# A change to a kernel

A Trainium2 kernel in raw Bass. Each change is traced through the code before it is run; then its result is given, and at the end why.

## The inputs

From the reference program:

~~~python
kernel_name = 'mk_conv_preact_d4_conv_nchw256_r4_035449'
~~~

The reference program's inputs, by name, type and shape:

~~~text
x: float32 [16, 64, 16, 16]
L0_conv_conv_w: float32 [68, 64]
L0_conv_conv_b: float32 [68]
L0_conv_fw3: float32 [64, 1, 3, 3]
L0_conv_fw5: float32 [64, 1, 5, 5]
L0_conv_fw7: float32 [64, 1, 7, 7]
L0_conv_key_w: float32 [1, 64]
L0_conv_key_b: float32 [1]
L0_conv_v1_w: float32 [4, 64]
L0_conv_v1_b: float32 [4]
L0_conv_ln_w: float32 [4]
L0_conv_ln_b: float32 [4]
L0_conv_v2_w: float32 [64, 4]
L0_conv_v2_b: float32 [64]
L1_conv_dw_w: float32 [64, 1, 3, 3]
L1_conv_dw_b: float32 [64]
L1_conv_om_w: float32 [216, 64]
L1_conv_om_b: float32 [216]
L1_conv_vp_w: float32 [64, 64]
L1_conv_vp_b: float32 [64]
L1_conv_op_w: float32 [64, 64]
L3_conv_alpha: float32 [64, 1, 1]
L3_conv_weight: float32 [64, 64, 3, 3]
~~~

## The kernel

This version passes the check below. Parts that the changes do not touch are left out, as marked.

~~~python
from contextlib import ExitStack
import concourse.bass as bass
from concourse import mybir
F32 = mybir.dt.float32
F16 = mybir.dt.float16
BF16 = mybir.dt.bfloat16
I32 = mybir.dt.int32
ALU = mybir.AluOpType
ACT = mybir.ActivationFunctionType
AX = mybir.AxisListType
B, C, HW, PX = 16, 64, 16, 256
P = 128
# ... lines 13 to 17 left out
NODE_BLOCKS = 32
REACH = 16
ARENA = 34816
SPLIT = 256.0
GN_EPS = 1e-5
SX_V1, SX_V2B, SX_DWB, SX_KEY, SX_N = 0, 32, 40, 48, 56
def bass_preact_convs(nc, x, toep3, toep5, toep7, toepd, pw0, pw1, pw2, bias_n, small_x, key_b,
# ... lines 25 to 29 left out
    with ctx:
        def sb(name, cols, dt=F32):
            return ctx.enter_context(nc.sbuf_tensor(name, [P, cols], dt))[:, :]
        def view(t, col, dims, p0=0, n=P):
            row = t.ap[0][0]
            return bass.AP(t.tensor, t.offset + p0 * row + col, [[row, n]] + [list(d) for d in dims])
# ... lines 36 to 38 left out
        def sem(name):
            if name not in sems:
                sems[name] = ctx.enter_context(nc.semaphore(name))
            return sems[name]
        xs = sb("xs", FULL)
        ident = sb("ident", P)
# ... lines 45 to 75 left out
        def cut(lo, n):
            assert lo + n <= ARENA
            return arena[:, lo:lo + n]
# ... lines 79 to 118 left out
        XT, xx = cut(4096, 2048), cut(6144, 2048)
        sq = cut(8192, 2048)
# ... lines 121 to 123 left out
        HH = cut(16384, 3072).bitcast(F16)
        MM = cut(19456, 3072).bitcast(F16)
        colacc = cut(22528, 48 * P)
        E = [cut(28672, 2048), cut(30720, 2048), cut(32768, 2048), cut(6144, 2048)]
        x2R = omN[0]
        xh2 = dN
        n2, rs = small[:, 0:32], small[:, 32:64]
        rowsum, row16, Ssum, dexp = small[:, 64:96], small[:, 96:128], small[:, 128:160], small[:, 160:192]
        rsS, simii = small[:, 192:224], small[:, 224:256]
        colsum = small[:, 300:332]
# ... lines 134 to 136 left out
        apad = cut(8192, 1296).bitcast(BF16)
        yout = cut(10240, 2048)
        pstat = small[:, 256:272]
        pavg = small[:, 272:288]
        pvar = small[:, 288:296]
        ps = ctx.enter_context(nc.psum_tensor("ps", [P, 4096], F32))[:, :]
        def bank(b, n=512):
            return ps[:, b * 512:b * 512 + n]
        def turned(q, which):
            return bank((3 * q + which) % 8).bitcast(F16)
        free_turned = [[("HHMM", 1)], [("HM", 1)], [("HHMM", 2)], [("HHMM", 3)]]
# ... lines 148 to 160 left out
        def slow_vector(dve):
# ... lines 162 to 164 left out
            for d in range(3):
                px = view(omX, (2 * TAPS + d) * PX, [(3 * PX, 3), (1, PX)])
                dve.tensor_scalar(px, px, xcol[:, 0:1], float(d - 1), ALU.add, ALU.add)
                py = view(omX, 3 * d * PX, [(PX, 3), (1, PX)])
                dve.scalar_tensor_tensor(out=py, in0=py, scalar=float(d - 1), in1=view(ytile, 0, [(0, 3), (1, PX)]),
                                         op0=ALU.add, op1=ALU.add)
# ... lines 171 to 177 left out
            with dve.Fori(0, HW) as r:
# ... lines 179 to 182 left out
                dve.tensor_scalar(hxS, hxS, 1.0, 0.0, ALU.add, ALU.max)
                dve.tensor_scalar(wrapped, xprime, float(HW - 1), -float(HW), ALU.is_ge, ALU.mult)
                settle()
                dve.scalar_tensor_tensor(out=xprime, in0=xprime, scalar=1.0, in1=wrapped, op0=ALU.add, op1=ALU.add)
                with dve.Fori(0, HW) as s:
# ... lines 188 to 194 left out
                    dve.tensor_scalar(hyS, hyS, 1.0, 0.0, ALU.add, ALU.max)
# ... lines 196 to 200 left out
                    dve.tensor_reduce(A[:, 0:PX], view(prS, 0, [(1, PX), (PX, TAPS)]), AX.X, ALU.add)
# ... lines 202 to 206 left out
                    dve.tensor_tensor(out=acc, in0=acc, in1=term, op=ALU.add)
# ... lines 208 to 210 left out
                for rows in range(2):
                    dve.tensor_copy(view(Vd, rows * PX, [(2 * PX, 8), (1, PX)]), view(ps, 0, [(PX, 8), (1, PX)]))
# ... lines 213 to 215 left out
            dve.tensor_copy(ps[:, 0:FULL], acc).then_inc(sem("window_sum"), 1)
        def slow_tensor(pe):
            with pe.Fori(0, HW) as r:
# ... lines 219 to 234 left out
        def _(sp):
            for c4 in range(C4):
                sp.dma_start(quad(xs, c4), nat(x, c4)).then_inc(sem("x_in"), 16)
            sp.dma_start(sN, dram(bias_n, 0, [(13, 32), (0, 4), (1, 13)])).then_inc(sem("bias_in"), 16)
            sp.wait_ge(sem("wt3_zero"), 1)
            toeplitz(sp, wt3, toep3, 3, "wt3_in")
            sp.wait_ge(sem("wt5_zero"), 1)
            toeplitz(sp, wt5, toep5, 5, "wt5_in")
            sp.wait_ge(sem("wt7_zero"), 1)
            toeplitz(sp, wt7, toep7, 7, "wt7_in")
            sp.wait_ge(sem("wtd_zero"), 1)
            toeplitz(sp, wtd, toepd, 3, "wtd_in")
            sp.dma_start(alphaT[:, :], dram(alpha, 0, [(0, 2), (1, 64)])).then_inc(sem("l3_in"), 16)
            if upto < 2:
                sp.wait_ge(sem("wtd_in"), 128)
                sp.wait_ge(sem("l3_in"), 16)
                sp.wait_ge(sem("raw12_in"), 32)
                return
            for b in (0, 1, 3, 4):
                s = b - 2
                sp.wait_ge(sem("v0_ready"), 4)
                sp.wait_ge(sem("vsh_zero"), 5)
                lo, n = max(0, -s), P - abs(s)
                sp.dma_start(view(vsh[b], 0, [(1, 2560)], lo, n),
                             view(vsh[2], 0, [(1, 2560)], lo + s, n)).then_inc(sem("vsh_in"), 16)
            sp.wait_ge(sem("l3_in"), 16)
            if upto < 3:
                return
            sp.wait_ge(sem("x2_ready"), 4)
            for c4 in range(C4):
                sp.dma_start(nat(scratch_x2, c4), quad(xs, c4)).then_inc(sem("x2_out"), 16)
            sp.wait_ge(sem("x2_out"), 64)
# ... lines 267 to 272 stand in the diff
            sp.wait_ge(sem("wraw_zero"), 1)
# ... lines 274 to 285 stand in the diff
        @block.gpsimd
        def _(pool):
            done = [0]
            def link(ins):
                ins.then_inc(sem("pool_step"), 1)
                done[0] += 1
                pool.wait_ge(sem("pool_step"), done[0])
            def diagonal(t, col, dims, pattern, base, mult, fill):
                v = view(t, col, dims)
                link(pool.affine_select(out=v, in_=v, compare_op=ALU.not_equal, fill=fill, base=base,
                                        pattern=pattern, channel_multiplier=mult))
            link(pool.memset(ident, 0.0))
            v = ident
            pool.affine_select(out=v, in_=v, compare_op=ALU.not_equal, fill=1.0, base=0,
                               pattern=[[-1, P]], channel_multiplier=1).then_inc(sem("ident_ready"), 1)
            pool.memset(wt5, 0.0).then_inc(sem("wt5_zero"), 1)
            pool.memset(wt7, 0.0).then_inc(sem("wt7_zero"), 1)
            pool.iota(iota_x, pattern=[[1, HW]], base=0, channel_multiplier=0,
                      allow_small_or_imprecise_dtypes=True).then_inc(sem("iota_ready"), 1)
            for t, w, value in ((mean256, 16, 1.0 / 256), (pair_mean, 2, 0.5)):
                link(pool.memset(t, value))
                v = view(t, 0, [(w, P // w), (1, w)])
                link(pool.affine_select(out=v, in_=v, compare_op=ALU.is_ge, fill=0.0, base=0,
                                        pattern=[[-w, P // w], [0, w]], channel_multiplier=1))
                last = pool.affine_select(out=v, in_=v, compare_op=ALU.is_ge, fill=0.0, base=w - 1,
                                          pattern=[[w, P // w], [0, w]], channel_multiplier=-1)
# ... lines 312 to 340 left out
            for d in (0, 16, -16):
                diagonal(adj, 0, [(1, P)], [[-1, P]], d, 1, SPLIT)
            diagonal(adj, 0, [(16, 8), (1, 15)], [[-16, 8], [-1, 15]], -1, 1, SPLIT)
            diagonal(adj, 1, [(16, 8), (1, 15)], [[-16, 8], [-1, 15]], 0, 1, SPLIT)
            diagonal(adj, P, [(1, P)], [[-1, P]], -112, 1, SPLIT)
            diagonal(adj, 2 * P, [(1, P)], [[-1, P]], 0, 1, SPLIT)
# ... lines 347 to 350 left out
            pool.tensor_copy(ident16, ident).then_inc(sem("graph_ready"), 1)
            if upto < 2:
                return
            pool.wait_ge(sem("x1_ready"), 8)
# ... lines 355 to 359 left out
            pool.memset(colacc[:, 0:REACH * P], 0.0).then_inc(sem("col_near"), 1)
            pool.memset(colacc[:, REACH * P:48 * P], 0.0).then_inc(sem("col_far"), 1)
# ... lines 362 to 373 left out
            pool.memset(apad, 0.0).then_inc(sem("apad_zero"), 1)
        @block.scalar
        def _(act):
# ... lines 377 to 385 left out
            def root(dst, src, add_eps=True):
                roots[0] += 1
                act.wait_ge(sem("root_asked"), roots[0])
                act.activation(dst, src, ACT.Sqrt, bias=eps[0:dst.shape[0], :] if add_eps else 0.0).then_inc(sem("root_given"), 1)
            def load_table(func):
                act.activation(unused, eps[:, :], func).then_inc(sem("table"), 1)
            act.wait_ge(sem("ones_ready"), 4)
            load_table(ACT.Sqrt)
            root(rstd[:, 0:4], view(mv, 1, [(2, 4)]))
# ... lines 395 to 402 left out
            for m, (l, g) in enumerate(conv_order):
                act.wait_ge(sem("conv_done"), m + 1)
                act.activation(ctxs[l][:, g * PX:(g + 1) * PX], bank(m % CONV_BANKS, PX), ACT.Gelu).then_inc(sem("gelu"), 1)
            act.wait_ge(sem("table"), 1)
            load_table(ACT.Exp)
            act.wait_ge(sem("key_centred"), 1)
            act.activation(kE[64:P, :], kC[0:64, :], ACT.Exp).then_inc(sem("key_exp"), 1)
            act.wait_ge(sem("table"), 2)
            load_table(ACT.Sqrt)
            root(vrs[0:16, :], vmv[0:16, 1:2])
            if upto < 2:
                return
            root(rstd[:, 0:4], view(mv, 1, [(2, 4)]))
# ... lines 416 to 441 left out
            def hats_x(ky, n, sides):
                act.wait_ge(sem("over"), 3 if ky == 0 else 4)
                for dx in range(3):
                    def taps(t, c):
                        return view(t, c + (3 * ky + dx) * PX, [(3 * PX, n), (1, PX)])
                    ins = act.activation(taps(hx, W), taps(hx, W), ACT.Identity, scale=nvalid[:, dx + 1:dx + 2],
                                         bias=valid[:, dx + 1:dx + 2])
                    if sides:
                        act.activation(taps(hx, 0), taps(omX, 2 * W), ACT.Relu, scale=nvalid[:, dx:dx + 1])
                        ins = act.activation(taps(hx, 2 * W), taps(omX, 2 * W), ACT.Relu, scale=valid[:, dx + 2:dx + 3])
                ins.then_inc(sem("hats_x"), 1)
            evacuate(0, 0)
            evacuate(0, 1)
            evacuate(1, 0)
            sizes(hy, 0, 8 * PX, 4)
            evacuate(1, 1)
            go_beyond(0, hy, 8 * PX)
            evacuate(2, 0)
            sizes(hy[:, 8 * PX:], 8 * PX, PX, 8)
            go_beyond(1, hy[:, 8 * PX:], PX)
            evacuate(2, 1)
            evacuate(3, 0)
            sizes(hx, 2 * W, 6 * PX, 12)
            evacuate(3, 1)
            go_beyond(2, hx, 6 * PX)
            hats_x(0, 2, False)
            sizes(hx[:, 6 * PX:], 2 * W + 6 * PX, 3 * PX, 16)
            go_beyond(3, hx[:, 6 * PX:], 3 * PX)
            hats_x(2, 1, True)
            if upto < 3:
                return
            root(rstd[:, 0:4], view(mv, 1, [(2, 4)]))
            act.wait_ge(sem("xhat2"), 4)
            for c4 in range(C4):
                act.dma_start(nat(scratch_hat, c4), quad(xh2, c4)).then_inc(sem("hat_out"), 16)
            act.wait_ge(sem("hat_out"), 64)
            for h in range(2):
                act.dma_start(view(X64, h * 2048, [(1, 2048)], 0, 64),
# ... lines 480 to 489 stand in the diff
                               ACT.Copy).then_inc(sem("h_copy"), 1)
                act.wait_ge(sem("m_half"), q + 1)
                act.activation(view(hm, q * 2048 + 192, [(256, 8), (1, 64)]), view(hm, q * 2048 + 128, [(256, 8), (1, 64)]),
                               ACT.Copy).then_inc(sem("m_copy"), 1)
# ... lines 494 to 526 stand in the diff
            done = [0]
            def link(ins):
                ins.then_inc(sem("dve_step"), 1)
                done[0] += 1
                dve.wait_ge(sem("dve_step"), done[0])
            last, roots = [None], [0]
            def inverse_root(t, least=None, meanwhile=None):
                roots[0] += 1
                last[0].then_inc(sem("root_asked"), 1)
                if meanwhile is not None:
                    meanwhile()
                dve.wait_ge(sem("root_given"), roots[0])
                if least is not None:
                    link(dve.tensor_scalar(t, t, least, None, ALU.max))
                link(dve.reciprocal(t, t))
            def group_norm(dst, ready, before=None):
                for q in range(NQ):
                    if before is not None:
                        before(q)
                    ins = dve.bn_stats(stats[:, 6 * q:6 * q + 6], xs[:, q * 512:(q + 1) * 512])
                    if q == NQ - 1:
                        link(ins)
                for q in range(NQ):
                    ins = dve.bn_aggr(mv[:, 2 * q:2 * q + 2], stats[:, 6 * q:6 * q + 6])
                last[0] = ins
                inverse_root(rstd[:, 0:4])
                for q in range(NQ):
# ... lines 554 to 561 left out
            dve.wait_ge(sem("ident_ready"), 1)
            dve.tensor_reduce(fold4, view(ident, 0, [(1, 4), (4, 32)]), AX.X, ALU.add).then_inc(sem("fold_ready"), 1)
            dve.tensor_reduce(fold16, view(ident, 0, [(1, 16), (16, 8)]), AX.X, ALU.add).then_inc(sem("fold_ready"), 1)
            dve.tensor_reduce(group_of[0:32, :], view(ident, 0, [(4, 8), (1, 4)], 0, 32), AX.X, ALU.add).then_inc(sem("fold_ready"), 1)
# ... lines 566 to 569 left out
            group_norm(xh, "xhat0", lambda q: dve.wait_ge(sem("x_in"), 64))
            dve.wait_ge(sem("iota_ready"), 1)
            link(dve.tensor_tensor(out=scr16, in0=fold16, in1=iota_x, op=ALU.mult))
            link(dve.tensor_reduce(xcol, scr16, AX.X, ALU.add))
# ... lines 574 to 588 left out
            for m, (l, g) in enumerate(conv_order):
                sl = slice(g * PX, (g + 1) * PX)
# ... lines 591 to 596 left out
                if l == 2:
                    dve.tensor_reduce(ctx_all[:, g * SLOT + PX:(g + 1) * SLOT], view(ctxs[2], g * PX, [(1, HW), (HW, HW)]),
                                      AX.X, ALU.add).then_inc(sem("rows3"), 1)
                link(dve.tensor_tensor(out=tmpg[:, 0:PX], in0=ctxs[l][:, sl], in1=gate, op=ALU.mult))
                dve.tensor_tensor(out=dst, in0=dst, in1=tmpg[:, 0:PX], op=ALU.add).then_inc(sem("ctx_summed"), 1)
# ... lines 602 to 607 left out
            def global_added(h):
                link(dve.tensor_tensor(out=view(tmp, h * 1024, [(PX, 4), (1, PX)]),
                                       in0=view(ctx_all, 4 * h * SLOT, [(SLOT, 4), (1, PX)]),
                                       in1=view(tmp, h * 1024, [(PX, 4), (1, PX)]), op=ALU.add))
# ... lines 612 to 619 left out
            link(dve.scalar_tensor_tensor(out=kS, in0=bank(7, PX), scalar=keyb[:, 0:1], in1=kC, op0=ALU.add, op1=ALU.add))
            dve.tensor_reduce(kmax[0:64, :], view(kS, 0, [(1, HW), (HW, HW)], 0, 64), AX.X, ALU.max).then_inc(sem("kmax"), 1)
            global_gated(0)
            dve.wait_ge(sem("kmax_turned"), 1)
            link(dve.tensor_reduce(gmax[0:16, :], view(bank(2), 0, [(1, 64)], 0, 16), AX.X, ALU.max))
            dve.tensor_scalar(diag[0:16, :], ident[0:16, 0:16], gmax[0:16, 0:1], None, ALU.mult).then_inc(sem("max_diag"), 1)
# ... lines 626 to 632 left out
            dve.tensor_reduce(Ey[64:P, :], view(kE, 0, [(1, HW), (HW, HW)], 64, 64), AX.X, ALU.add).then_inc(sem("v1_rows"), 1)
            dve.tensor_reduce(Fy[64:P, :], view(kC, 0, [(1, HW), (HW, HW)], 64, 64), AX.X, ALU.add).then_inc(sem("v1_rows"), 1)
            global_added(1)
            dve.wait_ge(sem("v1_done"), 1)
            link(dve.reciprocal(rden[0:16, :], view(bank(2), 256, [(1, 1)], 0, 16)))
            link(dve.scalar_tensor_tensor(out=vrow[0:16, :], in0=view(bank(2), 128, [(1, 4)], 0, 16),
                                          scalar=rden[0:16, 0:1], in1=rowN[0:16, 0:4], op0=ALU.mult, op1=ALU.add))
# ... lines 640 to 644 left out
            link(dve.tensor_tensor(out=vrow[0:16, :], in0=vrow[0:16, :], in1=rowN[0:16, 8:12], op=ALU.add))
# ... lines 646 to 653 left out
            link(dve.tensor_tensor(out=view(vadd, 0, [(HW, 8), (1, HW)]), in0=view(bank(3), 128, [(HW, 8), (1, HW)]),
                                   in1=view(sX, SX_V2B, [(1, 8), (0, HW)]), op=ALU.add))
            turned_back(3)
            link(dve.transpose(view(vaddN, 0, [(2 * HW, NQ), (HW, C2), (1, HW)]), view(vadd, 0, [(1, NQ), (HW, 8), (NQ, N4)])))
            def add_context(nq):
                for c2 in range(C2):
                    v = slice(nq * 512 + c2 * PX, nq * 512 + (c2 + 1) * PX)
                    dve.scalar_tensor_tensor(out=xs[:, v], in0=xs[:, v], scalar=vaddN[:, (2 * nq + c2) * HW:(2 * nq + c2) * HW + 1],
                                             in1=ctxs[0][:, v], op0=ALU.add, op1=ALU.add).then_inc(sem("x1_ready"), 1)
                dve.wait_ge(sem("x1_ready"), 2 * nq + 2)
# ... lines 664 to 692 left out
            def middle_hats_y(k, n, part):
                dve.wait_ge(sem("over"), part)
                v = hy[:, W + k * PX:W + (k + n) * PX]
                dve.tensor_scalar(v, v, -1.0, 1.0, ALU.mult, ALU.add).then_inc(sem("hats_y"), 1)
            def row_folds(by, bufs):
                first = True
                for dy in range(3):
# ... lines 700 to 705 left out
                    if not first:
                        link(dve.tensor_tensor(out=bufs[0], in0=bufs[0], in1=bufs[1], op=ALU.add))
                    first = False
            def row_weights(f):
                dve.tensor_copy(view(A, 0, [(4 * PX, 2), (1, PX)]), view(f, 0, [(8 * PX, 2), (1, PX)]))
                dve.tensor_tensor(out=view(A, PX, [(2 * PX, 2), (1, PX)]), in0=view(f, PX, [(4 * PX, 2), (1, PX)]),
                                  in1=view(f, 3 * PX, [(4 * PX, 2), (1, PX)]), op=ALU.add)
                link(dve.tensor_tensor(out=view(A, 2 * PX, [(1, PX)]), in0=view(f, 2 * PX, [(1, PX)]),
                                       in1=view(f, 4 * PX, [(1, PX)]), op=ALU.add))
                link(dve.tensor_tensor(out=view(A, 2 * PX, [(1, PX)]), in0=view(A, 2 * PX, [(1, PX)]),
                                       in1=view(f, 6 * PX, [(1, PX)]), op=ALU.add))
# ... lines 717 to 746 left out
            dve.tensor_reduce(oversum, over, AX.X, ALU.add).then_inc(sem("over_rows"), 1)
# ... lines 748 to 753 left out
            with dve.If(far == 0):
                dve.wait_ge(sem("vsh_in"), 64)
                m = 0
                for by in range(5):
# ... lines 758 to 760 left out
                    for bx in range(5):
                        for hh in range(2):
# ... lines 763 to 771 left out
                            else:
                                link(ins)
                                part = ring[(m - 2) % RING]
                                dve.tensor_tensor(out=part, in0=part, in1=ring[m % RING],
                                                  op=ALU.add).then_inc(sem("window_prod"), 1)
# ... lines 777 to 781 left out
                dve.wait_ge(sem("hats_x"), 2)
                dve.wait_ge(sem("vsh_in"), 64)
                slow_vector(dve)
            dve.wait_ge(sem("window_sum"), 1)
            for nq in range(NQ):
                dve.transpose(to_rows_in(oN, nq), cols(ps, 0, PX, nq)).then_inc(sem("window_turned"), 1)
            dve.wait_ge(sem("window_turned"), 4)
            dve.memset(scr16, 0.0).then_inc(sem("window_done"), 1)
            def add_output(q):
                if q % 2 == 0:
                    for s in range(2):
                        dve.wait_ge(sem("op_done"), q + s + 1)
                        v = view(xs, q * 512 + s * PX, [(512, 2), (1, PX)])
                        ins = dve.tensor_tensor(out=v, in0=v, in1=view(bank(4 + q + s), 0, [(PX, 2), (1, PX)]), op=ALU.add)
                        ins.then_inc(sem("x2_ready"), 1)
                dve.wait_ge(sem("x2_ready"), 2 * (q // 2) + 2)
            if upto < 3:
                for q in range(NQ):
                    add_output(q)
                return
            group_norm(xh2, "xhat2", add_output)
            for q in range(4):
                dve.wait_ge(sem("sq"), q + 1)
                last[0] = dve.tensor_reduce(n2[:, 8 * q:8 * q + 8], view(sq, q * 512, [(64, 8), (1, 64)]), AX.X, ALU.add)
            inverse_root(rs, 1e-8)
            link(dve.tensor_scalar(rsS, rs, SPLIT, None, ALU.mult))
# ... lines 808 to 813 stand in the diff
                dve.tensor_copy(view(hm, q * 2048, [(256, 8), (1, 64)]),
                                view(xx, q * 512, [(64, 8), (1, 64)])).then_inc(sem("h_half"), 1)
                dve.wait_ge(sem("h_half"), q + 1)
                dve.tensor_tensor(out=view(hm, q * 2048 + 128, [(256, 8), (1, 64)]),
                                  in0=view(xx, q * 512, [(64, 8), (1, 64)]),
                                  in1=view(hm, q * 2048, [(256, 8), (1, 64)]), op=ALU.subtract).then_inc(sem("m_half"), 1)
            for q in range(4):
# ... lines 821 to 858 stand in the diff
                                         op0=ALU.max, op1=ALU.add).then_inc(sem("x3_ready"), 1)
# ... lines 860 to 866 stand in the diff
                for b in range(4 * h, 4 * h + 4):
                    ins = dve.bn_stats(stats[:, 6 * b:6 * b + 6], x3N[:, b * PX:(b + 1) * PX])
                link(ins)
                for b in range(4 * h, 4 * h + 4):
                    ins = dve.bn_aggr(mv[:, 2 * b:2 * b + 2], stats[:, 6 * b:6 * b + 6])
                link(ins)
                means, variances = view(mv, 8 * h, [(2, 4)]), view(mv, 8 * h + 1, [(2, 4)])
# ... lines 874 to 880 stand in the diff
                inverse_root(rsd)
                for b in range(4):
                    v = slice((4 * h + b) * PX, (4 * h + b + 1) * PX)
                    ins = dve.tensor_scalar(sgn[:, v], x3N[:, v], pav[:, b:b + 1], rsd[:, b:b + 1], ALU.subtract, ALU.mult)
                link(ins)
                v = sgn[:, h * 1024:(h + 1) * 1024]
                link(dve.tensor_scalar(v, v, alphaT[:, 0:1], 2.0, ALU.is_gt, ALU.mult))
# ... lines 888 to 895 stand in the diff
        def _(pe):
            def pointwise(dst, w, nset, s, src, h, ready):
                for c2 in range(C2):
                    ins = pe.matmul(dst, w[:, (c2 * nset + s) * P:(c2 * nset + s + 1) * P],
                                    view(src, h * 1024 + c2 * PX, [(512, 2), (1, PX)]), start=(c2 == 0), stop=(c2 == 1))
                ins.then_inc(sem(ready), 1)
            def depthwise(dst, wt, k, src, g, ready):
                r = k // 2
                rows = [0] + [d for d in range(-r, r + 1) if d]
                for n, dy in enumerate(rows):
                    y0, y1 = max(0, -dy), HW - max(0, dy)
                    ins = pe.matmul(view(dst, y0 * HW, [(1, (y1 - y0) * HW)]), view(wt, g * k + dy + r, [(8 * k, P)]),
                                    view(src, g * PX + (y0 + dy) * HW, [(1, (y1 - y0) * HW)]),
                                    start=(n == 0), stop=(n == k - 1))
                ins.then_inc(sem(ready), 1)
            def key_values(g):
                pe.wait_ge(sem("rows3"), g + 1)
                pe.wait_ge(sem("ctx_summed"), ctx_sums(conv_order.index((2, g))))
# ... lines 914 to 919 stand in the diff
                for s in range(3):
                    pointwise(bank(3 * h + s), k0, 3, s, xh, h, "l0_pw")
            pe.wait_ge(sem("t_turned"), 4)
            pe.wait_ge(sem("l0_pw_bias"), 6)
            for m, (l, g) in enumerate(conv_order):
                k = (3, 5, 7)[l]
                if g == 0:
                    pe.wait_ge(sem(("wt3_in", "wt5_in", "wt7_in")[l]), 128)
                need = 0 if m < CONV_BANKS else m - CONV_BANKS + 1
                if l:
                    need = max(need, conv_order.index((l - 1, g)) + 1)
                if need:
                    pe.wait_ge(sem("gelu"), need)
                depthwise(bank(m % CONV_BANKS, PX), (wt3, wt5, wt7)[l], k, (tX, ctxs[0], ctxs[1])[l], g, "conv_done")
                if l == 2 and g:
                    key_values(g - 1)
            key_values(G - 1).then_inc(sem("kv_done"), 1)
            pe.wait_ge(sem("gelu"), 24)
            pe.wait_ge(sem("means_ready"), 2)
            pe.matmul(bank(0, P), mean256, view(ctx_all, PX, [(SLOT, G), (1, HW)]), start=True, stop=True).then_inc(sem("glob_done"), 1)
            pe.wait_ge(sem("rowsums"), 1)
            pe.matmul(bank(1, HW), mean256, rowsums, start=True, stop=True).then_inc(sem("kvg_done"), 1)
            pe.wait_ge(sem("kmax"), 1)
            pe.transpose(view(bank(2), 0, [(1, 64)], 0, 16), kmax[0:64, :], ident[0:64, 0:64]).then_inc(sem("kmax_turned"), 1)
            pe.wait_ge(sem("max_diag"), 1)
            pe.wait_ge(sem("ones_ready"), 4)
            pe.matmul(view(bank(3), 0, [(1, 16)], 0, 64), ones[0:16, 0:64], diag[0:16, :], start=True,
                      stop=True).then_inc(sem("max_spread"), 1)
            pe.wait_ge(sem("v1_rows"), 2)
            pe.matmul(view(bank(2), 128, [(1, 4)], 0, 16), Fy[64:P, :], view(mean256, 64, [(HW, 4)], 64, 64), start=True, stop=True)
            pe.matmul(view(bank(2), 256, [(1, 1)], 0, 16), Ey[64:P, :], view(mean256, 64, [(1, 1)], 64, 64), start=True,
                      stop=True).then_inc(sem("v1_done"), 1)
            pe.wait_ge(sem("v1_relu"), 1)
            pe.transpose(view(bank(2), 320, [(1, HW)], 0, 32), vwide[0:16, :], ident[0:16, 0:16]).then_inc(sem("v1_turned"), 1)
            pe.wait_ge(sem("vdiag"), 1)
            pe.wait_ge(sem("v2k_ready"), 1)
# ... lines 956 to 961 stand in the diff
                depthwise(view(bank(g // 2), (g % 2) * PX, [(1, PX)]), wtd, 3, xX, g, "dw_done")
            pe.wait_ge(sem("k1_ready"), 1)
            for h in range(2):
                for s in range(2):
                    pointwise(bank(4 + 2 * s + h), k1, 10, 8 + s, xh1, h, "value_done")
            pe.wait_ge(sem("dN_ready"), 4)
            pe.wait_ge(sem("dw_bias"), G)
            def size_of_offsets():
                pe.wait_ge(sem("over_rows"), 1)
                pe.matmul(bank(4)[0:1, 0:1], oversum, ones[:, 0:1], start=True, stop=True).then_inc(sem("over_all"), 1)
            for js in range(4):
                for h in range(2):
                    for s in range(2):
                        if js == 1:
                            pe.wait_ge(sem("value_bias"), 2 * h + s + 1)
                        elif js > 1:
                            pe.wait_ge(sem("maps_bias"), 4 * (js - 2) + 2 * h + s + 1)
                        pointwise(bank(4 * (js % 2) + 2 * s + h), k1, 10, 2 * js + s, dN, h, "maps_done")
            pe.wait_ge(sem("maps_bias"), 13)
            size_of_offsets()
            pe.wait_ge(sem("flag"), 1)
            far = pe.value_load(flag[0:1, 0:1], min_val=0, max_val=1)
            with pe.If(far == 0):
                for m in range(PRODUCTS):
                    pe.wait_ge(sem("window_prod"), m + 1 if m < PRODUCTS - 2 else m + 3)
                    for q in range(2):
                        ins = pe.matmul(bank(2 * (m % 2) + q), ident, view(ring[m % RING], 512 * q, [(1, 512)]),
# ... lines 989 to 992 left out
            pe.wait_ge(sem("k2_ready"), 1)
            for h in range(2):
                pe.wait_ge(sem("window_turned"), 2 * h + 2)
                for s in range(2):
                    pointwise(bank(4 + 2 * h + s), k2, 2, s, oN, h, "op_done")
            if upto < 3:
                return
            for q in range(4):
                pe.wait_ge(sem(f"X64_in{q // 2}"), 16)
                for j in range(8):
                    i = 8 * q + j
                    ins = pe.transpose(view(bank(q), 64 * j, [(1, 64)]), X64[0:64, i * P:(i + 1) * P], ident[0:64, 0:64])
                ins.then_inc(sem("xt_done"), 1)
            pe.wait_ge(sem("graph_ready"), 1)
            pe.wait_ge(sem("xt"), 4)
            pe.wait_ge(sem("x2_ready"), 4)
            for q in range(4):
                pe.wait_ge(sem("h_half"), q + 1)
                pe.wait_ge(sem("m_copy"), q + 1)
                pe.wait_ge(sem("h_copy"), q + 1)
                for which in range(3):
                    t = 3 * q + which
                    if t >= 8:
                        for name, n in free_turned[t - 8]:
                            pe.wait_ge(sem(name), n)
                    for j in range(8):
                        ins = pe.transpose(view(turned(q, which), P * j, [(1, P)]),
# ... lines 1020 to 1036 stand in the diff
                    for t, m in enumerate((HH, MM)):
                        ins = pe.matmul(bank(b0 + q), w, m[:, bass.ds(i * P + 512 * q, 512)], start=(t == 0),
                                        stop=(t == 1 and q > 0))
                    if q == 0:
# ... lines 1041 to 1055 stand in the diff
                    ins = pe.transpose(view(ps, (1 - h) * 2048 + i * P, [(1, P)]), colacc[:, (16 * h + i) * P:(16 * h + i + 1) * P],
                                       ident)
                ins.then_inc(sem("col_turned"), 1)
# ... lines 1059 to 1078 stand in the diff
    from concourse.bass_utils import run_bass_kernel_spmd as run
    a = {k: np.asarray(v) for k, v in inputs.items()}
    arrays = lay_out(np, a)
    nc = bacc.Bacc("TRN2", target_bir_lowering=False, num_devices=1)
    args = [nc.dram_tensor(f"in_{n}", v.shape, mybir.dt.from_np(v.dtype), kind="ExternalInput").ap()
            for n, v in arrays.items()]
    args.append(nc.dram_tensor("out_0", (B * C * PX,), F32, kind="ExternalOutput").ap())
    bass_preact_convs(nc, *args)
    r = run(nc, [{f"in_{n}": v for n, v in arrays.items()}], core_ids=[0])
    return r.results[0]["out_0"].reshape(B, C, HW, HW)
def lay_out(np, a):
    f = np.float32
    def toeplitz(ws):
        k = ws.shape[-1]
        r = k // 2
        t = np.zeros((8, HW, HW, 8, k), f)
        w = ws.reshape(8, 8, k, k).transpose(1, 0, 2, 3)
        for x in range(HW):
            for x1 in range(max(0, x - r), min(HW, x + r + 1)):
                t[:, x1, x] = w[..., x1 - x + r]
        return t
    def rows(w):
        return w.reshape(-1, 8, 4, 2).transpose(2, 1, 3, 0).reshape(32, 2, -1)
    def outs(v):
        return v.reshape(v.shape[:-1] + (8, 4, 2)).transpose(tuple(range(v.ndim - 1)) + (v.ndim + 1, v.ndim, v.ndim - 1)) \
                .reshape(v.shape[:-1] + (2, 32))
# ... lines 1105 to 1137 left out
~~~

## The check

Each version is built for the chip and then run in the instruction-level simulator with its race detector on. The run must end, and the outputs must be finite and agree with the reference within bounds. A version can fail by a data race, a semaphore race, a deadlock, NaN or inf, wrong values, a read of memory that it has not written, or a refusal by the build. The simulator fills memory that was never written with NaN and refuses most reads of bytes that still belong to an earlier tile.

## Change 1, to the kernel above

~~~diff
--- before.py
+++ after.py
@@ -267,6 +267,9 @@
             sp.wait_ge(sem("X64_in0"), 16)
             sp.wait_ge(sem("X64_in1"), 16)
             sp.dma_start(x2R, dram(scratch_x2, 0, [(64, P), (8192, 32), (1, 64)])).then_inc(sem("x2R_in"), 16)
+            sp.wait_ge(sem("HHMM"), 4)
+            for t in (HH, MM):
+                sp.dma_start(t[:, 4096:6144], t[:, 0:2048]).then_inc(sem("wrap_in"), 16)
             if upto < 4:
                 sp.wait_ge(sem("x2R_in"), 16)
                 return
@@ -274,12 +277,12 @@
             for b2 in range(2):
                 sp.dma_start(view(wraw, b2 * 64, [(P, TAPS), (1, 64)], 64 * b2, 64),
                              dram(sign_w, 0, [(576, 64), (64, TAPS), (1, 64)])).then_inc(sem("l3_in"), 16)
-            for h in range(2):
-                sp.wait_ge(sem("x3_ready"), h + 1)
+            for h in (1, 0):
+                sp.wait_ge(sem("x3_ready"), 2 - h)
                 sp.dma_start(dram(scratch_x3, h * 131072, [(64, P), (8192, 16), (1, 64)]),
                              x3R[:, h * 1024:(h + 1) * 1024]).then_inc(sem(f"x3_out{h}"), 16)
-            for q in range(4):
-                sp.wait_ge(sem("y_ready"), q + 1)
+            for i, q in enumerate((2, 3, 0, 1)):
+                sp.wait_ge(sem("y_ready"), i + 1)
                 sp.dma_start(dram(out, q * 65536, [(PX, P), (32768, 2), (1, PX)]),
                              view(yout, q * 512, [(PX, 2), (1, PX)])).then_inc(sem("y_out"), 16)
             sp.wait_ge(sem("y_out"), 64)
@@ -480,10 +483,11 @@
                               dram(scratch_hat, h * 2048, [(4096, 64), (1, 2048)])).then_inc(sem(f"X64_in{h}"), 16)
             for q in range(4):
                 act.wait_ge(sem("xt_done"), q + 1)
+                act.activation(sq[:, q * 512:(q + 1) * 512], bank(q), ACT.Square).then_inc(sem("sq"), 1)
+            for q in range(4):
+                if q == 2:
+                    root(rs, n2, add_eps=False)
                 act.activation(XT[:, q * 512:(q + 1) * 512], bank(q), ACT.Copy).then_inc(sem("xt"), 1)
-                act.wait_ge(sem("xt"), q + 1)
-                act.activation(sq[:, q * 512:(q + 1) * 512], XT[:, q * 512:(q + 1) * 512], ACT.Square).then_inc(sem("sq"), 1)
-            root(rs, n2, add_eps=False)
             for q in range(4):
                 act.wait_ge(sem("xx"), q + 1)
                 act.activation(view(hm, q * 2048 + 64, [(256, 8), (1, 64)]), view(xx, q * 512, [(64, 8), (1, 64)]),
@@ -494,33 +498,31 @@
             for q in range(4):
                 act.wait_ge(sem("turn_done"), 3 * q + 2)
                 act.activation(HM[:, q * 1024:(q + 1) * 1024], turned(q, 1), ACT.Copy).then_inc(sem("HM"), 1)
-            for r in range(2):
-                act.wait_ge(sem("far_done"), r + 1)
-                act.activation(E[r], ps[:, r * 2048:(r + 1) * 2048], ACT.Exp, scale=0.5 / SPLIT ** 2).then_inc(sem("exp_done"), 1)
             def span_exp(i, k):
                 act.wait_ge(sem("span_done"), i + 1)
-                act.activation(E[(k + 2) % 4], ps[:, (k % 2) * 2048:(k % 2 + 1) * 2048], ACT.Exp, scale=0.5 / SPLIT ** 2,
+                act.activation(E[k], ps[:, (k % 2) * 2048:(k % 2 + 1) * 2048], ACT.Exp, scale=0.5 / SPLIT ** 2,
                                accum_out=rowsum[:, bass.ds(i, 1)]).then_inc(sem("exp_done"), 1)
             for i in range(4):
-                if i >= 2:
-                    act.wait_ge(sem("far_sum"), i - 1)
                 span_exp(i, i)
-            with act.Fori(1, NODE_BLOCKS // 4 - 1) as it:
+            with act.Fori(1, NODE_BLOCKS // 4) as it:
                 for k in range(4):
                     act.wait_ge(sem("col_near"), 4 * it + k - 2)
                     span_exp(4 * it + k, k)
-            for i in range(NODE_BLOCKS - 4, NODE_BLOCKS):
-                act.wait_ge(sem("col_near"), i - 2)
-                span_exp(i, i % 4)
+            for t in range(2):
+                act.wait_ge(sem("col_near"), NODE_BLOCKS - 2 + t)
+                act.wait_ge(sem("far_done"), t + 1)
+                act.activation(E[t], ps[:, t * 2048:(t + 1) * 2048], ACT.Exp, scale=0.5 / SPLIT ** 2).then_inc(sem("exp_done"), 1)
             act.wait_ge(sem("simii"), 1)
             act.activation(dexp, simii, ACT.Exp, scale=0.5, bias=half[:, :]).then_inc(sem("dexp"), 1)
+            act.wait_ge(sem("table"), 3)
+            load_table(ACT.Sqrt)
             if upto < 4:
                 return
-            for h in range(2):
+            for h in (1, 0):
                 act.wait_ge(sem(f"x3_out{h}"), 16)
                 act.dma_start(view(x3N, h * 1024, [(PX, 4), (1, PX)]),
                               dram(scratch_x3, h * 131072, [(PX, P), (32768, 4), (1, PX)])).then_inc(sem(f"x3N_in{h}"), 16)
-            for h in range(2):
+            for h in (1, 0):
                 root(rstd[:, 4 * h:4 * h + 4], pvar[:, 4 * h:4 * h + 4])
         @block.vector
         def _(dve):
@@ -808,6 +810,7 @@
             link(dve.tensor_tensor(out=simii, in0=n2, in1=rs, op=ALU.mult))
             dve.tensor_tensor(out=simii, in0=simii, in1=rs, op=ALU.mult).then_inc(sem("simii"), 1)
             for q in range(4):
+                dve.wait_ge(sem("xt"), q + 1)
                 dve.tensor_tensor(out=view(xx, q * 512, [(64, 8), (1, 64)]), in0=view(XT, q * 512, [(64, 8), (1, 64)]),
                                   in1=view(rsS, q * 8, [(1, 8), (0, 64)]), op=ALU.mult).then_inc(sem("xx"), 1)
                 dve.wait_ge(sem("xx"), q + 1)
@@ -821,38 +824,32 @@
                 for t, (dst, which) in enumerate(((HH, 0), (MM, 2))):
                     dve.wait_ge(sem("turn_done"), 3 * q + which + 1)
                     dve.tensor_copy(dst[:, q * 1024:(q + 1) * 1024], turned(q, which)).then_inc(sem("HHMM"), 1)
-            dve.wait_ge(sem("HHMM"), 8)
-            dve.tensor_copy(HH[:, 4096:6144], HH[:, 0:2048]).then_inc(sem("HHMM"), 1)
-            dve.tensor_copy(MM[:, 4096:6144], MM[:, 0:2048]).then_inc(sem("HHMM"), 1)
-            for r in range(2):
-                dve.wait_ge(sem("exp_done"), r + 1)
-                dve.tensor_reduce(row16[:, 16 * r:16 * r + 16], view(E[r], 0, [(P, 16), (1, P)]), AX.X,
-                                  ALU.add).then_inc(sem("far_sum"), 1)
             def add_span(i, k):
-                dve.wait_ge(sem("exp_done"), i + 3)
+                dve.wait_ge(sem("exp_done"), i + 1)
                 for name, lo, hi in (("col_far", 8, REACH), ("col_near", 1, 8)):
                     dve.wait_ge(sem(name), i + 1)
                     cc = colacc[:, bass.ds((i + lo) * P, (hi - lo) * P)]
-                    dve.tensor_tensor(out=cc, in0=cc, in1=E[(k + 2) % 4][:, lo * P:hi * P], op=ALU.add).then_inc(sem(name), 1)
+                    dve.tensor_tensor(out=cc, in0=cc, in1=E[k][:, lo * P:hi * P], op=ALU.add).then_inc(sem(name), 1)
             with dve.Fori(0, NODE_BLOCKS // 4) as it:
                 for k in range(4):
                     add_span(4 * it + k, k)
-            dve.wait_ge(sem("col_far"), NODE_BLOCKS + 1)
-            dve.wait_ge(sem("col_near"), NODE_BLOCKS + 1)
-            dve.tensor_tensor(out=colacc[:, 0:2048], in0=colacc[:, 0:2048], in1=colacc[:, 4096:6144],
-                              op=ALU.add).then_inc(sem("col_folded"), 1)
+            dve.wait_ge(sem("dexp"), 1)
+            dve.wait_ge(sem("x2R_in"), 16)
             for h in (1, 0):
+                n, c = slice(16 * h, 16 * h + 16), h * 1024
+                if h == 0:
+                    dve.wait_ge(sem("col_far"), NODE_BLOCKS + 1)
+                    dve.wait_ge(sem("col_near"), NODE_BLOCKS + 1)
+                    dve.tensor_tensor(out=colacc[:, 0:2048], in0=colacc[:, 0:2048], in1=colacc[:, 4096:6144],
+                                      op=ALU.add).then_inc(sem("col_folded"), 1)
+                dve.wait_ge(sem("exp_done"), NODE_BLOCKS + 2 - h)
+                link(dve.tensor_reduce(row16[:, n], view(E[1 - h], 0, [(P, 16), (1, P)]), AX.X, ALU.add))
                 dve.wait_ge(sem("col_turned"), 2 - h)
-                ins = dve.tensor_reduce(colsum[:, 16 * h:16 * h + 16], view(ps, (1 - h) * 2048, [(P, 16), (1, P)]), AX.X, ALU.add)
-            link(ins)
-            link(dve.tensor_tensor(out=Ssum, in0=rowsum, in1=row16, op=ALU.add))
-            link(dve.tensor_tensor(out=Ssum, in0=Ssum, in1=colsum, op=ALU.add))
-            link(dve.reciprocal(Ssum, Ssum))
-            dve.wait_ge(sem("dexp"), 1)
-            link(dve.tensor_tensor(out=Ssum, in0=Ssum, in1=dexp, op=ALU.mult))
-            dve.wait_ge(sem("x2R_in"), 16)
-            for h in range(2):
-                c = h * 1024
+                dve.tensor_tensor(out=Ssum[:, n], in0=rowsum[:, n], in1=row16[:, n], op=ALU.add)
+                link(dve.tensor_reduce(colsum[:, n], view(ps, (1 - h) * 2048, [(P, 16), (1, P)]), AX.X, ALU.add))
+                link(dve.tensor_tensor(out=Ssum[:, n], in0=Ssum[:, n], in1=colsum[:, n], op=ALU.add))
+                link(dve.reciprocal(Ssum[:, n], Ssum[:, n]))
+                link(dve.tensor_tensor(out=Ssum[:, n], in0=Ssum[:, n], in1=dexp[:, n], op=ALU.mult))
                 link(dve.tensor_tensor(out=view(o2, c, [(64, 16), (1, 64)]), in0=view(XT, c, [(64, 16), (1, 64)]),
                                        in1=view(Ssum, 16 * h, [(1, 16), (0, 64)]), op=ALU.mult))
                 dve.scalar_tensor_tensor(out=x3R[:, c:c + 1024], in0=o2[:, c:c + 1024], scalar=0.0, in1=x2R[:, c:c + 1024],
@@ -860,7 +857,7 @@
             if upto < 4:
                 return
             dve.wait_ge(sem("apad_zero"), 1)
-            for h in range(2):
+            for h in (1, 0):
                 dve.wait_ge(sem(f"x3N_in{h}"), 16)
                 pst, pav, pvr, rsd = (t[:, 8 * h:8 * h + 8] if t is pstat or t is pavg else t[:, 4 * h:4 * h + 4]
                                       for t in (pstat, pavg, pvar, rstd))
@@ -874,7 +871,7 @@
                 dve.tensor_copy(pst[:, 0:4], means)
                 link(dve.tensor_tensor(out=pst[:, 4:8], in0=means, in1=means, op=ALU.mult))
                 dve.tensor_tensor(out=pst[:, 4:8], in0=pst[:, 4:8], in1=variances, op=ALU.add).then_inc(sem("pstat"), 1)
-                dve.wait_ge(sem("pair_done"), h + 1)
+                dve.wait_ge(sem("pair_done"), 2 - h)
                 link(dve.tensor_copy(pav, bank(h, 8)))
                 link(dve.tensor_tensor(out=pvr, in0=pav[:, 0:4], in1=pav[:, 0:4], op=ALU.mult))
                 last[0] = dve.tensor_tensor(out=pvr, in0=pav[:, 4:8], in1=pvr, op=ALU.subtract)
@@ -888,8 +885,8 @@
                 dve.tensor_scalar(view(apad, h * 4 * 324 + 19, [(324, 4), (18, 16), (1, 16)]),
                                   view(sgn, h * 1024, [(PX, 4), (16, 16), (1, 16)]), 1.0, None,
                                   ALU.subtract).then_inc(sem("apad"), 1)
-            for q in range(4):
-                dve.wait_ge(sem("l3_done"), q + 1)
+            for i, q in enumerate((2, 3, 0, 1)):
+                dve.wait_ge(sem("l3_done"), i + 1)
                 dve.tensor_tensor(out=yout[:, q * 512:(q + 1) * 512], in0=x3N[:, q * 512:(q + 1) * 512],
                                   in1=bank(2 + q), op=ALU.add).then_inc(sem("y_ready"), 1)
         @block.tensor
@@ -914,6 +911,13 @@
                 pe.wait_ge(sem("kvk_ready"), 2)
                 return pe.matmul(bank(7, SLOT), kvk[:, g * P:(g + 1) * P], ctx_all[:, g * SLOT:(g + 1) * SLOT],
                                  start=(g == 0), stop=(g == G - 1))
+            def warm_up(n, b=7):
+                for _ in range(n):
+                    ins = pe.matmul(bank(b, P), ident, ident, start=True, stop=True)
+                ins.then_inc(sem("warm"), 1)
+            pe.wait_ge(sem("ident_ready"), 1)
+            pe.wait_ge(sem("x_in"), 64)
+            warm_up(12)
             pe.wait_ge(sem("k0_ready"), 1)
             for h in range(2):
                 pe.wait_ge(sem("xhat0"), 2 * h + 2)
@@ -956,6 +960,8 @@
             pe.matmul(bank(3)[:, 128:256], v2k[0:32, :], vdiag[0:32, :], start=True, stop=True).then_inc(sem("v2_done"), 1)
             if upto < 2:
                 return
+            pe.wait_ge(sem("x1_ready"), 8)
+            warm_up(14)
             pe.wait_ge(sem("xX_turned"), 4)
             pe.wait_ge(sem("wtd_in"), 128)
             for g in range(G):
@@ -1020,17 +1026,14 @@
                                            view(hm, (8 * q + j) * 256 + 64 * which, [(1, P)]), ident16)
                     ins.then_inc(sem("turn_done"), 1)
             pe.wait_ge(sem("HM"), 4)
-            pe.wait_ge(sem("HHMM"), 10)
+            pe.wait_ge(sem("HHMM"), 8)
             def half_products(dst, i, col, n, stop=True):
                 w = HM[:, bass.ts(i, P)] if not isinstance(i, int) else HM[:, i * P:(i + 1) * P]
                 pe.matmul(dst, w, HH[:, col:col + n], start=True, stop=False)
                 return pe.matmul(dst, w, MM[:, col:col + n], start=False, stop=stop)
-            for r in range(2):
-                for i in range(16 * r, 16 * r + 16):
-                    ins = half_products(view(ps, r * 2048 + (i - 16 * r) * P, [(1, P)]), i, (i + 16) * P, P)
-                ins.then_inc(sem("far_done"), 1)
             def span(i, k, edges):
-                pe.wait_ge(sem("exp_done"), i + 1)
+                if not isinstance(i, int) or i >= 2:
+                    pe.wait_ge(sem("exp_done"), i - 1)
                 b0 = (k % 2) * 4
                 w = HM[:, bass.ds(i * P, P)]
                 for q in range(4):
@@ -1041,15 +1044,23 @@
                         ins = pe.matmul(bank(b0, edges.ap[1][1]), identS, edges, start=False, stop=True)
                 ins.then_inc(sem("span_done"), 1)
             even, odd = adj16[:, 0:3 * P], adj16[:, 3 * P:6 * P]
-            with pe.Fori(0, NODE_BLOCKS // 4 - 1) as it:
+            for k in range(4):
+                span(k, k, (even, odd)[k % 2])
+            pe.wait_ge(sem("wrap_in"), 32)
+            with pe.Fori(1, NODE_BLOCKS // 4 - 1) as it:
                 for k in range(4):
                     span(4 * it + k, k, (even, odd)[k % 2])
             for k, edges in enumerate((even, odd, adj_last, adj16[:, 3 * P:4 * P])):
                 span(NODE_BLOCKS - 4 + k, k, edges)
+            for t in range(2):
+                pe.wait_ge(sem("exp_done"), NODE_BLOCKS - 1 + t)
+                for i in range(REACH):
+                    ins = half_products(view(ps, t * 2048 + i * P, [(1, P)]), i + REACH * (1 - t), (i + REACH * t) * P, P)
+                ins.then_inc(sem("far_done"), 1)
             pe.wait_ge(sem("col_far"), NODE_BLOCKS + 1)
             pe.wait_ge(sem("col_near"), NODE_BLOCKS + 1)
-            pe.wait_ge(sem("exp_done"), NODE_BLOCKS + 2)
             for h in (1, 0):
+                pe.wait_ge(sem("exp_done"), NODE_BLOCKS + 2 - h)
                 if h == 0:
                     pe.wait_ge(sem("col_folded"), 1)
                 for i in range(16):
@@ -1059,20 +1070,24 @@
             if upto < 4:
                 return
             def pair_means(h):
-                pe.wait_ge(sem("pstat"), h + 1)
+                pe.wait_ge(sem("pstat"), 2 - h)
                 pe.matmul(bank(h, 8), pair_mean, pstat[:, 8 * h:8 * h + 8], start=True, stop=True).then_inc(sem("pair_done"), 1)
-            pair_means(0)
+            pe.wait_ge(sem("x3N_in1"), 16)
+            warm_up(8, 0)
+            pair_means(1)
+            warm_up(12, 0)
             pe.wait_ge(sem("wsgn"), 2)
-            for q in range(4):
-                if q == 2:
-                    pair_means(1)
-                pe.wait_ge(sem("apad"), q // 2 + 1)
+            pe.wait_ge(sem("warm"), 4)
+            for i, q in enumerate((2, 3, 0, 1)):
+                pe.wait_ge(sem("apad"), i // 2 + 1)
                 for t in range(TAPS):
                     ky, kx = divmod(t, 3)
                     ins = pe.matmul(bank(2 + q), wsgn[:, t * P:(t + 1) * P],
                                     view(apad, 2 * q * 324 + ky * 18 + kx, [(324, 2), (18, 16), (1, 16)]),
                                     start=(t == 0), stop=(t == TAPS - 1))
                 ins.then_inc(sem("l3_done"), 1)
+                if i == 0:
+                    pair_means(0)
 def kernel(**inputs):
     import numpy as np
     import concourse.bacc as bacc
~~~

### Trace

1. The diff in order.
   - SP: two SBUF copies fill `HH` and `MM` columns 4096:6144 from 0:2048 on `wrap_in`. The x3 halves go out as 1, 0 and the y quarters as 2, 3, 0, 1.
   - ACT: `Square` reads PSUM `bank(q)` directly, and the `XT` copies follow with the root at q == 2. Span i uses `E[k]`. The far exps move last, one more Sqrt table load is added, and the halves reverse.
   - DVE: waits `xt` before `xx`. The wrap copies and `far_sum` go. `exp_done` offsets change, and the row/column sums and x3 are done per half.
   - PE: three warm-up sites (four calls) on banks 7 and 0 with `warm`. Spans come first and far products last. `HHMM` drops from 10 to 8, and pair means and convolutions are reordered.

2. Wrap copy. `HHMM` counts HH q0 = 1, MM q0 = 2, HH q1 = 3, MM q1 = 4. Columns 0:2048 are q0 and q1, so `sp.wait_ge(sem("HHMM"), 4)` covers both sources. DVE then writes only columns 2048:4096, which are disjoint from the source and the target 4096:6144. Two DMAs give 32, and PE waits for the full 32. The Trainium skill (DMA bandwidth page) says only the full increment means that all data landed, and 32 is the full total of both.

3. Which spans read the wrap? Span i reads columns i*128 to i*128+2048. The unguarded spans 0..3 end at 2432. Column 4096 is first passed at i = 17, after `wrap_in`. Span 31 ends at 6016, under 6144. Columns 2048:2432 come from q2, covered by `HHMM` 8.

4. Could the earlier wrap write hit a live buffer? The targets are arena 18432:19456 and 21504:22528. `HHMM` 4 follows transposes that waited on `xt` 4, so X64 is dead by then. `XT`, `xx`, `sq`, `colacc` and `E` are elsewhere. The places of `hm` and `HM` are left out, but they coexist with HH and MM in the passing kernel.

5. Square before XT. PE reuses banks 0..3 after `xt` 4. Are the Square reads ordered before that? PE also waits `h_half`, which follows `xx`, `rsS`, `n2` and `sq` 4, a full semaphore chain. DVE needs `XT` written before `xx`, and the new `dve.wait_ge(sem("xt"), q + 1)` supplies that. The root on ACT waits for `root_asked`, which needs only the four `sq` increments already issued. DVE then gets `root_given`, and copies q2 and q3 follow on ACT: no cycle.

6. Span PSUM slots. Spans 0 and 1 use banks 0..3 and 4..7 without an `exp_done` wait. All twelve turned tiles were evacuated by `HM` 4 and `HHMM` 8. Span 2 waits `exp_done` 1 (span 0). Span 17 waits 16, which is span 15. Span 31 waits 30, which is span 29. Parities match.

7. Span E slots. Spans 0..3 take E[0]..E[3] fresh. E[3] is `xx`, whose readers finished before the turned transposes. Span 4 waits `col_near` 2, which is the memset plus add_span(0). Span 16 waits 14, i.e. add_span(12). Span 31 waits 29, i.e. add_span(27), the previous E[3]. The loop bound 1..7 covers i = 4..31. In add_span, i = 0 waits `exp_done` 1 and i = 31 waits 32, both exact.

8. Far products. PE t = 0 waits `exp_done` 31: span 30 has left banks 0..3. t = 1 waits 32: span 31 has left banks 4..7. ACT waits `col_near` 30 for E[0] (span 28) and 31 for E[1] (span 29), plus `far_done` 1 and 2, and produces `exp_done` 33 and 34. Indices: t = 0 takes rows i+16 against columns i, and t = 1 takes rows i against columns i+16. These are the old pairs, with the wrapped block read from its original. Each start/accumulate pair finishes before the next start in the bank, so clearing the bits loses nothing.

9. Sums by half. h = 1 reduces E[0] into `row16` 16:32 after 33, and h = 0 reduces E[1] into 0:16 after 34. That fits step 8. PE transposes blocks 16..31 into `ps` 0:2048 after 33, then blocks 0..15 into 2048:4096 after 34 and `col_folded`. The fold writes colacc 0:2048 and PE's h = 1 transposes read 2048:4096, so there is no overlap. DVE issues the fold without waiting for `col_turned` 2, hence no deadlock. `Ssum` is written without its own link, then a linked reduce follows on the same queue before the next read. That intervening instruction and its wait match the Vector page of the Trainium skill: a semaphore or an intervening op removes the stale read.

10. Is anything overwritten in the widened window? While x3R, o2 and x3N of half 1 are written, colacc blocks 0..15 and 32..47 and E[1] remain live. DVE waits `dexp`, which is issued after the second far exp, so HH, HM and MM are dead once `col_turned` 1 arrives. The places of `o2`, `x3R` and `x3N` are left out, so an alias cannot be judged. Nothing printed shows one.

11. Tail order. SP sends h = 1 at `x3_ready` 1, ACT loads x3N half 1 first, and DVE normalises h = 1 first. ACT's roots run 1, 0 with `pvar[4h]`, matching. `pstat` and `pair_done` use 2-h. PE runs q = 2 after `apad` 1, then pair_means(0), q = 3 with `apad` 1, and q = 0, 1 with `apad` 2. q = 2, 3 lie at apad images 4..7, half 1. pair_means(0) needs only `pstat` 2, which DVE gives after finishing half 1. `l3_done`, yout and SP all use 2, 3, 0, 1.

12. Warm-ups. The first writes bank 7 after `ident_ready` 1; nothing printed uses the bank yet, and operands are initialised. The second writes bank 7 after `x1_ready` 8, when DVE's `kS` read of bank 7 has long finished; later writers there are PE. The third and fourth write bank 0. Their guard `x3N_in1` descends from `x3_ready` 1, after the colsum read of banks 0..3. Convolution q = 2 writes bank 4, read by colsum of half 0. `apad` 1 comes from DVE after both sum halves, which closes it. The calls total 4, so `warm` 4 is reachable.

13. Table load. The printed loads bring `table` to 3, and `act.wait_ge(sem("table"), 3)` is met. ACT alone writes `unused`.

14. Removed counts. `far_sum` and `HHMM` 9 and 10 no longer exist, and no printed wait asks for them. Pool lines 355 to 359 and 362 to 373 are left out. SP now parks on `HHMM` 4 before the sign weights, and no printed part of the HHMM chain needs those.

15. Weighing: no printed line gives a fault. The riskiest new access is the early DMA wrap, closed by `HHMM` 4 on the source and `pe.wait_ge(sem("wrap_in"), 32)` on the reader. Next is PSUM bank 0 for warm-up, closed by `x3N_in1`. The remaining doubt is the unseen placement of x3R, x3N and o2. The forecast is a pass.

Verdict before the run: it passes the check (chance of passing: 84 in 100).

### Result

The version passed the check.

## Why change 1 passed

A near version failed with a data race:

~~~text
PsumBankConflict: PSUM bank conflict (core 0): PE WRITE(ps) and the earlier DVE READ(ps) both use PSUM bank 7, partitions 0-31, and nothing orders them: the earlier instruction is DVE instruction #401 and engine PE is only synchronized with DVE instructions through #398.
Prior Instruction I-1433 : DVE TensorReduce out=[dt.float32@small_set+300:[[1200, 128], [1, 16]]] in=[dt.float32@ps_set+2048:[[4096, 128], [128, 16], [1, 128]]] op=AluOpType.add axis=AxisListType.X  update:S[dve_step]++1
[cut]
~~~

From that version to this one:

~~~diff
--- before.py
+++ after.py
@@ -912,7 +912,7 @@
                 return pe.matmul(bank(7, SLOT), kvk[:, g * P:(g + 1) * P], ctx_all[:, g * SLOT:(g + 1) * SLOT],
                                  start=(g == 0), stop=(g == G - 1))
-            def warm_up(n):
+            def warm_up(n, b=7):
                 for _ in range(n):
-                    ins = pe.matmul(bank(7, P), ident, ident, start=True, stop=True)
+                    ins = pe.matmul(bank(b, P), ident, ident, start=True, stop=True)
                 ins.then_inc(sem("warm"), 1)
             pe.wait_ge(sem("ident_ready"), 1)
@@ -1074,7 +1074,7 @@
                 pe.matmul(bank(h, 8), pair_mean, pstat[:, 8 * h:8 * h + 8], start=True, stop=True).then_inc(sem("pair_done"), 1)
             pe.wait_ge(sem("x3N_in1"), 16)
-            warm_up(8)
+            warm_up(8, 0)
             pair_means(1)
-            warm_up(12)
+            warm_up(12, 0)
             pe.wait_ge(sem("wsgn"), 2)
             pe.wait_ge(sem("warm"), 4)
~~~

The tail warm-up could break most easily. PE starts it after `pe.wait_ge(sem("x3N_in1"), 16)`. That semaphore descends from `x3_out1` and so from `x3_ready` 1, which DVE gives at the end of its `h == 1` pass. It orders PE after the `colsum` read of `ps` 0:2048, banks 0 to 3, but not after the `h == 0` read of `ps` 2048:4096, banks 4 to 7.

The near version ran `warm_up(8)` and `warm_up(12)` on bank 7. The message names PE's write and DVE #401, a `TensorReduce` of `ps_set+2048` into `small_set+300`. That is the `colsum` reduce for `h == 0`. PE was synchronized with DVE only through #398.

The passing version differs in `warm_up(n, b=7)` and in the calls `warm_up(8, 0)` and `warm_up(12, 0)`. Bank 0's last DVE reader was the linked `h == 1` reduce, before `x3_ready` 1. The later writes to banks 4 and 5 wait on `apad`, which DVE raises after both passes.

The rule is the message's and the Trainium skill's PSUM page: two engines on one bank and 32-partition quadrant need an order, whatever the addresses.

On a chip. No chip run of this version is shown, and a pass in the simulator leaves that open.

The trace in hindsight. The forecast was right. Step 12 decided it: it took the guard back to `x3_ready` 1 and matched bank 0 to the read of banks 0..3, and it tied bank 4 to `apad` 1. Recounted: wrap first read at span 17, `exp_done` 31 and 32 before the far products, `col_near` 30 and 31 before E[0] and E[1], `warm` total 4.

Step 15 ranked the wrap DMA above this access, though the near version shows bank choice was the tighter point. Steps 4 and 10 rested on left-out placements of `hm`, `HM`, `o2`, `x3R` and `x3N`, and step 13 on the left-out declaration of `unused`. The pass settles these for the checker only.

To carry over. When filler matmuls are added to a kernel whose tail is split into halves, trace the guard before them to the exact half it proves finished, and check that the PSUM bank they write has no reader in the other half that nothing orders against them.
